# A change to a kernel

A Trainium2 kernel in raw Bass. Each change is traced through the code before it is run; then its result is given, and at the end why.

## The inputs

From the reference program:

~~~python
kernel_name = 'mk_recurrent_d2_jaxref_r8_cbd5b3'
~~~

The reference program's inputs, by name, type and shape:

~~~text
L0_attn_hidden_states: float32 [2, 1024, 128]
L0_attn_Wq: float32 [128, 128]
L0_attn_bq: float32 [128]
L0_attn_Wk: float32 [128, 128]
L0_attn_bk: float32 [128]
L0_attn_Wv: float32 [128, 128]
L0_attn_bv: float32 [128]
L0_attn_Wo: float32 [128, 128]
L0_attn_bo: float32 [128]
L0_attn_rel_emb: float32 [257, 8]
L0_attn_M: float32 [16, 8, 8]
L0_attn_z: float32 [16, 8]
L0_attn_gate_alpha: float32 []
L0_ffn_gate_w: float32 [32, 128]
L0_ffn_gate_bias: float32 [32]
L0_ffn_w_gate: float32 [32, 64, 128]
L0_ffn_w_up: float32 [32, 64, 128]
L0_ffn_w_down: float32 [32, 128, 64]
L0_ffn_sh_gate: float32 [128, 128]
L0_ffn_sh_up: float32 [128, 128]
L0_ffn_sh_down: float32 [128, 128]
L1_attn_Wqkv: float32 [128, 384]
L1_attn_Wproj: float32 [128, 128]
L1_attn_lambda_q1: float32 [64]
L1_attn_lambda_k1: float32 [64]
L1_attn_lambda_q2: float32 [64]
L1_attn_lambda_k2: float32 [64]
L1_ffn_Wqkv: float32 [6, 128, 3072]
L1_ffn_q_scale: float32 [6, 64]
L1_ffn_k_scale: float32 [6, 64]
L1_ffn_Wo: float32 [6, 1024, 128]
L1_ffn_ln_g: float32 [6, 128]
L1_ffn_ln_b: float32 [6, 128]
L1_ffn_W1: float32 [6, 128, 682]
L1_ffn_b1: float32 [6, 682]
L1_ffn_W2: float32 [6, 341, 128]
L1_ffn_b2: float32 [6, 128]
~~~

## The kernel

This version passes the check below. Parts that the changes do not touch are left out, as marked.

~~~python
from contextlib import ExitStack
import concourse.bass as bass
from concourse import mybir
F32 = mybir.dt.float32
BF16 = mybir.dt.bfloat16
ALU = mybir.AluOpType
ACT = mybir.ActivationFunctionType
AX = mybir.AxisListType
P = 128
B, S, D = 2, 1024, 128
T = B * S
NT = T // P
# ... lines 13 to 17 left out
HD = 8
# ... lines 19 to 21 left out
KROWS = NPACK * HD
QPART = (0, 0, 1, 1, 0, 2)
KPART = (0, 1, 0, 1, 2, 0)
# ... lines 25 to 50 left out
    def sb(self, name, shape, dt=F32):
        return self.ctx.enter_context(self.nc.sbuf_tensor(f"{self.name}_{name}", shape, dt))
    def ps(self, name, shape, dt=F32):
# ... lines 54 to 57 left out
    def block(self):
        return self.ctx.enter_context(self.nc.Block())
def stage_norm(nc, name, ident, xT, xnT, x_dram=None, ident_dram=None):
# ... lines 61 to 65 left out
        ps = st.ps("turned", [P, 8, CH])
# ... lines 67 to 69 left out
        block = st.block()
        @block.sync
        def _(sp):
            if x_dram is not None:
                sp.dma_start(ident[:], ident_dram).then_inc(loaded, 16)
                sp.dma_start(x[:], x_dram.rearrange("(n p) d -> p n d", p=P)).then_inc(loaded, 16)
        @block.tensor
        def _(pe):
            if x_dram is not None:
                pe.wait_ge(loaded, 32)
            for n in range(NT):
                src = x[:, n, :] if x_dram is not None else xT[:, n * P:(n + 1) * P]
                mm = pe.transpose(ps[:, n // 4, (n % 4) * P:(n % 4 + 1) * P], src, ident[:])
                if n % 4 == 3:
                    mm.then_inc(tokens_turned, 1)
            pe.wait_ge(normed, 1)
            for n in range(NT):
                mm = pe.transpose(ps[:, 4 + n // 4, (n % 4) * P:(n % 4 + 1) * P], xc[:, n, :], ident[:])
                if n % 4 == 3:
                    mm.then_inc(turned, 1)
        @block.scalar
        def _(act):
            for c in range(NC):
                act.wait_ge(tokens_turned, c + 1)
                if x_dram is not None:
                    dst = xT[:, c * CH:(c + 1) * CH]
                else:
                    dst = x[:, 4 * c:4 * c + 4, :].rearrange("p n d -> p (n d)")
                act.copy(dst, ps[:, c, :]).then_inc(tokens_ready, 1)
            act.wait_ge(var_ready, 1)
            act.activation(small[:, 2, :], small[:, 1, :], ACT.Sqrt).then_inc(std_ready, 1)
# ... lines 101 to 127 left out
def stage_project0(nc, d, xT, xnT, qT, vaug):
    with Stage(nc, "proj0") as st:
# ... lines 130 to 142 left out
        ps = st.ps("qkv", [P, 8, CH])
# ... lines 144 to 147 left out
        block = st.block()
        NLOAD = 9
        @block.sync
        def _(sp):
# ... lines 152 to 176 left out
            for v in range(4):
                sp.wait_ge(split_done, v + 1)
                for blk in range(NPACK):
                    part = (QPART if v == 0 else KPART)[blk]
# ... lines 181 to 213 left out
        def _(act):
            for c in range(NC):
                act.wait_ge(mm_done, 2 * c + 1)
                act.activation(qT[:, c * CH:(c + 1) * CH], ps[:, 2 * (c % 2), :], ACT.Identity,
                               bias=bq[:, 0:1]).then_inc(copied, 1)
                act.wait_ge(mm_done, 2 * c + 2)
                act.activation(kT[:, 0, c * CH:(c + 1) * CH], ps[:, 2 * (c % 2) + 1, :], ACT.Identity,
                               bias=bk[:, 0:1]).then_inc(copied, 1)
            for c in range(NC):
                act.wait_ge(bound_mm, c + 1)
                act.copy(bound[:, c * CH:(c + 1) * CH], ps[0:H0, c, :]).then_inc(bound_ready, 1)
# ... lines 225 to 261 left out
GH = 8
# ... lines 263 to 293 left out
def stage_attention0(nc, d, vaug, ident):
    with Stage(nc, "attn0") as st:
# ... lines 296 to 302 left out
        pr = st.sb("pr", [P, 8, CH])
        vh = st.sb("vh", [P, 2, 2, ST, VW])
        ob = st.sb("ob", [P, 2, CH])
        ps = st.ps("ps", [P, 8, CH])
# ... lines 307 to 317 left out
        qk_done, rel_added, exp_done = st.sem("qk_done"), st.sem("rel_added"), st.sem("exp_done")
        pv_done, out_copied, v_copied, pool_begun = (st.sem("pv_done"), st.sem("out_copied"), st.sem("v_copied"),
                                                     st.sem("pool_begun"))
        block = st.block()
# ... lines 322 to 402 left out
        def _(pool):
            def copy_values(n, slot):
                pool.tensor_copy(vh[:, slot, :, :, 0:HD + 1], vaug[:, bass.ds(2 * n, 2), :, :]).then_inc(v_copied, 1)
            pool.memset(vh[:], 0.0).then_inc(zeroed, 1)
            pool.wait_ge(zeroed, 1)
            copy_values(0, 0)
            copy_values(1, 1)
            with pool.Fori(0, GP * NG // 2 - 1) as i:
                for s in range(2):
                    pool.wait_ge(pv_done, ST * (2 * i + 1 + s) + 2)
                    pool.sem_inc(pool_begun, 1)
                    copy_values(2 * i + 2 + s, s)
        @block.tensor
        def _(pe):
# ... lines 417 to 454 left out
            def windows(g, s, w):
                blk, D_ = w // 3, w % 3
                lo, hi = max(D_ - 1, 0), ST - (1 if D_ == 0 else 0)
                width = (hi - lo) * GH
# ... lines 459 to 491 left out
            def weigh(g, p, J):
# ... lines 493 to 496 left out
                for e in range(2):
                    for c in range(2):
                        quad = 32 * (2 * e + c)
                        mm = pe.matmul(ps[quad:quad + VW, OUT, :], vh[:, p % 2, e, J, :],
                                       pr[:, (4 * J + 2 * e + c) % 8, :], start=(J == 0), stop=(J == ST - 1),
                                       skip_group_check=True, tile_position=(0, quad))
# ... lines 503 to 580 left out
        def _(dve):
# ... lines 582 to 595 left out
            def add_rel(g, p, a):
# ... lines 597 to 605 left out
                dve.tensor_tensor(bank, bank, rel[:, 2 * p + e, J, D_:D_ + count, :].rearrange("p d i -> p (d i)"),
                                  ALU.add).then_inc(rel_added, 1)
            dve.sem_inc(rel_added, 1)
            dve.sem_inc(out_copied, 1)
            dve.sem_inc(stored[0], 16)
            dve.sem_inc(stored[1], 16)
# ... lines 612 to 630 left out
def stage_combine0(nc, d, xT, sT):
    with Stage(nc, "comb0") as st:
        num, den, glob_den = st.sb("num", [P, T]), st.sb("den", [P, T]), st.sb("glob_den", [P, T])
        qT = st.sb("qT", [P, T])
# ... lines 635 to 639 left out
        ps = st.ps("ps", [P, 8, CH])
# ... lines 641 to 645 left out
        block = st.block()
        @block.sync
        def _(sp):
            sp.dma_start(qT[:], d["x_stash"][1]).then_inc(q_back, 16)
            for b in range(B):
                rows = d["o0"][b * H0:(b + 1) * H0, :, :]
                sp.dma_start(num[:, b * S:(b + 1) * S], rows[:, 0:HD, :]).then_inc(sums, 16)
                sp.dma_start(den[:, b * S:(b + 1) * S],
                             rows[:, HD:HD + 1, :].broadcast_to((H0, HD, S))).then_inc(sums, 16)
            for dst, src in ((wo, d["woT"]), (bo, d["bo"]), (mrep, d["mrep"]), (z, d["z"]), (blk, d["headblk"])):
                sp.dma_start(dst[:], src).then_inc(weights, 16)
            sp.dma_start(gate[:, 0:1], d["alpha"].partition_broadcast(P)).then_inc(weights, 16)
            sp.dma_start(xT[:], d["x_stash"][0]).then_inc(x_back, 16)
            sp.wait_ge(x_back, 16)
        @block.scalar
        def _(act):
            act.wait_ge(weights, 16 * 6)
            act.activation(gate[:, 1:2], gate[:, 0:1], ACT.Sigmoid).then_inc(gate_ready, 1)
            act.wait_ge(neg_ready, 1)
            act.activation(neg[:], neg[:], ACT.Exp).then_inc(exp_ready, 1)
            for c in range(NC):
                act.wait_ge(projected, c + 1)
                act.activation(sT[:, c * CH:(c + 1) * CH], ps[:, c, :], ACT.Identity, bias=bo[:, 0:1])
        @block.tensor
        def _(pe):
            pe.wait_ge(blocks_ready, 1)
            for c in range(NC):
                pe.matmul(ps[:, c, :], mblk[:], sig[:, c * CH:(c + 1) * CH], start=True, stop=True)
                mm = pe.matmul(ps[:, 4 + c, :], zblk[:], sig[:, c * CH:(c + 1) * CH], start=True, stop=True)
            mm.then_inc(glob, 1)
            pe.wait_ge(mixed, 1)
            for c in range(NC):
                pe.matmul(ps[:, c, :], wo[:], num[:, c * CH:(c + 1) * CH],
                          start=True, stop=True).then_inc(projected, 1)
        @block.vector
        def _(dve):
            link = Chain(dve, chain)
            dve.wait_ge(q_back, 16)
            dve.tensor_scalar(neg[:], qT[:], 0.0, None, ALU.min).then_inc(neg_ready, 1)
# ... lines 685 to 689 left out
            dve.tensor_tensor(sig[:], sig[:], neg[:], ALU.add).then_inc(blocks_ready, 1)
# ... lines 691 to 702 left out
            dve.scalar_tensor_tensor(num[:], num[:], gate[:, 1:2], glob_den[:], ALU.mult,
                                     ALU.add).then_inc(mixed, 1)
# ... lines 705 to 708 left out
def stage_route(nc, d, xnT):
    with Stage(nc, "route") as st:
# ... lines 711 to 715 left out
        ident = st.sb("ident", [P, P])
        cT = st.sb("cT", [E_, T])
        ps = st.ps("ps", [P, CH])
# ... lines 719 to 721 left out
        block = st.block()
        @block.sync
        def _(sp):
            sp.dma_start(gw[:], d["gate_wT"]).then_inc(loaded, 16)
            sp.dma_start(gb[:], d["gate_bias"].partition_broadcast(P)).then_inc(loaded, 16)
            sp.dma_start(ident[:], d["ident"]).then_inc(loaded, 16)
            sp.wait_ge(copied, 4)
            sp.dma_start(d["combineT"], cT[:]).then_inc(stored, 16)
            sp.wait_ge(stored, 16)
        @block.tensor
        def _(pe):
            pe.wait_ge(loaded, 48)
            for n in range(NT):
                mm = pe.matmul(ps[:, n * E_:(n + 1) * E_], xnT[:, n * P:(n + 1) * P], gw[:], start=True, stop=True)
            mm.then_inc(logits, 1)
            pe.wait_ge(weighted, 1)
            for n in range(NT):
                mm = pe.transpose(psT[:, n // 4, (n % 4) * P:(n % 4 + 1) * P], pick[:, n, :], ident[:])
                if n % 4 == 3:
                    mm.then_inc(turned, 1)
        @block.scalar
        def _(act):
            act.wait_ge(logits, 1)
            act.activation(score[:].rearrange("p a b -> p (a b)"), ps[:], ACT.Sigmoid).then_inc(scored, 1)
            for c in range(4):
                act.wait_ge(turned, c + 1)
                act.copy(cT[:, c * CH:(c + 1) * CH], psT[:, c, :]).then_inc(copied, 1)
# ... lines 749 to 781 left out
def stage_experts(nc, d, xnT, sT, xT):
    NP = E_ // 2
    with Stage(nc, "moe") as st:
# ... lines 785 to 788 left out
        ps = st.ps("ps", [P, 4, CH])
# ... lines 790 to 797 left out
        block = st.block()
        @block.sync
        def _(sp):
            def load(src, slot):
                sp.dma_start(w[:, slot, :, :], src).then_inc(loaded[slot], 16)
            def load_weights(i, slot):
                for e in range(2):
                    row = d["combineT"][bass.ds(2 * i + e, 1), :]
                    sp.dma_start(cb[e * EI:(e + 1) * EI, slot, :],
                                 row.broadcast_to((EI, T))).then_inc(cb_loaded[slot], 16)
# ... lines 808 to 819 left out
        def _(pe):
# ... lines 821 to 826 left out
            def down(slot, c, k, first=False):
                pe.wait_ge(h_scaled, k + 1)
                pe.matmul(acc[:, c, :], w[:, slot, 2, :], h[:, c % 2, :], start=first, stop=False,
                          skip_group_check=True).then_inc(down_done, 1)
# ... lines 831 to 859 left out
        def _(act):
            def silu(c, k):
                act.wait_ge(up_done, k + 1)
                act.wait_ge(h_ready, k + 1)
                act.activation(g[:, c % 2, :], ps[:, 2 * (c % 2), :], ACT.Silu).then_inc(silu_done, 1)
            for c in range(4):
                silu(c, c)
            with act.Fori(0, NP) as i:
                for c in range(4):
                    silu(c, 4 * i + 4 + c)
            for c in range(4):
                act.wait_ge(down_done, 4 * (NP + 1) + 4)
                act.activation(y[:, c * CH:(c + 1) * CH], acc[:, c, :], ACT.Silu).then_inc(out_silu, 1)
        @block.vector
        def _(dve):
# ... lines 875 to 880 left out
            dve.sem_inc(h_ready, 2)
            dve.sem_inc(down_done, 4)
# ... lines 883 to 893 left out
        def _(pool):
            for c in range(4):
                pool.wait_ge(h_ready, c + 3)
                pool.sem_inc(h_scaled, 1)
            with pool.Fori(0, NP // 2) as i:
                for s in range(2):
                    slot = 1 - s
                    pool.wait_ge(cb_loaded[slot], 32 * (i + 1))
                    for c in range(4):
                        k = 4 * (2 * i + 1 + s) + c
                        pool.wait_ge(h_ready, k + 3)
                        pool.tensor_tensor(h[:, c % 2, :], h[:, c % 2, :], cb[:, slot, c * CH:(c + 1) * CH],
                                           ALU.mult).then_inc(h_scaled, 1)
# ... lines 907 to 916 left out
        block = st.block()
        @block.sync
        def _(sp):
            sp.dma_start(m[:], d["negmask"]).then_inc(loaded, 16)
            sp.wait_ge(ready, 1)
            sp.dma_start(d["ones1"], ones[0:1, :]).then_inc(stored, 16)
            for h in range(2):
                sp.dma_start(d["k1"][:, :, B * NK1 + h, :].rearrange("v e s -> (v e) s"), ones[0:3 * HD, :]
                             ).then_inc(stored, 16)
            for h in range(2 * QPK):
                sp.dma_start(d["q1"][:, :, B * NQ1 + h, :].rearrange("v e s -> (v e) s"), ones[0:3 * HD, :]
                             ).then_inc(stored, 16)
            sp.wait_ge(stored, 16 * (3 + 2 * QPK))
        @block.vector
        def _(dve):
            dve.memset(ones[:], 1.0).then_inc(ready, 1)
            dve.tensor_copy(identb[:], ident[:])
            dve.wait_ge(loaded, 16)
            dve.tensor_copy(negmask[:], m[:])
def stage_project1(nc, d, xnT, vaug):
    with Stage(nc, "proj1") as st:
# ... lines 938 to 941 left out
        ps = st.ps("ps", [P, 6, CH])
# ... lines 943 to 947 left out
        block = st.block()
# ... lines 949 to 982 left out
        def _(pe):
            pe.wait_ge(loaded, 16)
            for n in range(NT):
                mm = pe.matmul(pv[:, n // 8, (n % 8) * NV:(n % 8 + 1) * NV], xnT[:, n * P:(n + 1) * P],
                               w[:, 2 * D + NV:2 * D + 2 * NV], start=True, stop=True)
                if n % 8 == 7:
                    mm.then_inc(v_mm, 1)
            k = 0
            for j, (lo, hi) in enumerate(((0, D), (D, 2 * D), (2 * D, 2 * D + NV))):
                for c in range(NC):
                    if k >= 6:
                        pe.wait_ge(mm_used, k - 5)
                    pe.matmul(ps[0:hi - lo, k % 6, :], w[:, lo:hi], xnT[:, c * CH:(c + 1) * CH],
                              start=True, stop=True).then_inc(mm_done, 1)
                    k += 1
        @block.scalar
        def _(act):
# ... lines 1000 to 1003 left out
            for j, rows in enumerate((P, P, NV)):
                for c in range(NC):
                    act.wait_ge(mm_done, k + 1)
                    act.copy(r0[0:rows, j, c * CH:(c + 1) * CH], ps[0:rows, k % 6, :]).then_inc(mm_used, 1)
# ... lines 1008 to 1016 left out
        def _(dve):
            link = Chain(dve, chain)
            dve.memset(vaug[:], 1.0).then_inc(ones_ready, 1)
            for j, rows in enumerate((P, P, NV)):
                dve.wait_ge(mm_used, NC * (j + 1))
                split_parts(link, dve, r0[0:rows, j, :], parts[0:rows, j, 0, :], parts[0:rows, j, 1, :],
                            parts[0:rows, j, 2, :], r1[0:rows, :], r2[0:rows, :])
                dve.sem_inc(split_done, 1)
NLOADS = 3 + 4
def load_packed(eng, dst, src, parts, signal):
    blk = n = 0
    while blk < NPACK:
# ... lines 1029 to 1031 left out
        rows = dst[blk * HD:end * HD]
        eng.dma_start(rows, src[parts[blk]:parts[blk] + end - blk]).then_inc(signal, 16)
# ... lines 1034 to 1039 left out
PRU = 8
OROW = QPK
# ... lines 1042 to 1087 left out
def stage_attention1(nc, d, vaug, ident, identb, negmask):
    NKH = B * NK1
    NB = KROWS + 1
    with Stage(nc, "attn1") as st:
# ... lines 1092 to 1098 left out
        pr = st.sb("pr", [P, PRU, 2, CH])
        vh = st.sb("vh", [P, 2, ST, VW])
        ob = st.sb("ob", [P, 2, CH])
        ps = st.ps("ps", [P, 8, CH])
# ... lines 1103 to 1109 left out
        qk_done, exp_done = st.sem("qk_done"), st.sem("exp_done")
        pv_done, out_copied, begun = st.sem("pv_done"), st.sem("out_copied"), st.sem("begun")
        pool_begun = st.sem("pool_begun")
        block = st.block()
# ... lines 1114 to 1116 left out
        def _(sp):
# ... lines 1118 to 1124 left out
            def load_rows(k, slot):
                for h in range(QPK):
                    row = 64 * (h // 2) + KROWS
# ... lines 1128 to 1136 left out
            for slot in range(2):
                for half in range(2):
                    row = 64 * half + KROWS
                    sp.dma_start(kp[row:row + 1, slot, :], d["ones1"]).then_inc(ones_loaded, 16)
# ... lines 1141 to 1163 left out
        def _(pool):
# ... lines 1165 to 1184 left out
            with pool.Fori(0, NKH // 4) as i:
                for s in range(4):
                    kv = 4 * i + s
                    for a in range(UNITS):
                        if a == 7:
                            pool.wait_ge(pv_done, GROUPS * kv + GROUPS)
                            pool.sem_inc(pool_begun, 1)
                            copy_values(kv + 1, (s + 1) % 2)
                        if a == 10:
                            pool.wait_ge(loaded[(s + 2) % 4], 16 * NLOAD * (i + 1 + (1 if s >= 2 else 0)))
                            pool.sem_inc(pool_begun, 1)
                            turn_heads((s + 2) % 4)
        @block.tensor
        def _(pe):
# ... lines 1199 to 1208 left out
            def max_step(kv, slot, i, first=False):
                kind, p, u = MAX_STEPS[i]
                pos = STEP_POS[i]
                if kind == "turn":
# ... lines 1213 to 1216 left out
                    pe.transpose(ps[0:QPK * ST, MAXB + pos % RING, 0:P], mcol[:].rearrange("p h u -> p (h u)"),
                                 ident[:]).then_inc(rows_turned, 1)
# ... lines 1219 to 1226 left out
                for half in range(2):
                    bank = ps[:, MAXB + (pos + half) % RING, :]
                    rows = halves[half]
# ... lines 1230 to 1233 left out
                    if kind == "diag":
                        for b in range(4):
                            mm = pe.matmul(bank[:, b * P:(b + 1) * P], queries(b // 2, 2 * u + b % 2),
                                           keys(2 * u + b % 2, 2 * u + b % 2 + 1), start=False, stop=True,
                                           skip_group_check=True)
# ... lines 1239 to 1252 left out
            def qk(kv, slot, a):
                p = a // 11
                pe.wait_ge(exp_done, kv * UNITS + a + 1 + UNITS)
# ... lines 1256 to 1258 left out
                for J, c, at in hidden_parts(a):
                    for e in range(2):
                        pe.matmul(ps[:, 2 * (a % 2) + e, at:at + P], identb[:], negmask[:, 0, :], start=first, stop=True,
                                  skip_group_check=True)
                    first = False
                for J, c, at in PAIR_UNITS[a % 11]:
                    tiles = later_tiles(J, c)
                    for e in range(2):
                        rows = halves[e]
# ... lines 1268 to 1271 left out
            def pv(kv, slot, g):
                last = 11 * (g // PIECES) + PV_UNITS[g % PIECES][-1]
                pe.wait_ge(exp_done, kv * UNITS + last + 3 + UNITS)
# ... lines 1275 to 1278 left out
                for i in PV_UNITS[g % PIECES]:
                    unit = (UNITS * slot + 11 * (g // PIECES) + i) % PRU
                    for J, c, at in PAIR_UNITS[i]:
                        tiles = later_tiles(J, c)
                        for e in range(2):
                            quad = 32 * (2 * e + c)
                            mm = pe.matmul(ps[quad:quad + VW, OUT, (4 - tiles) * P:CH], vh[:, slot % 2, J, :],
                                           pr[:, unit, e, at:at + tiles * P], start=(J == 0), stop=(J == ST - 2 + c),
                                           skip_group_check=True, tile_position=(0, quad))
                mm.then_inc(pv_done, 1)
            pe.sem_inc(qk_done, 1)
            pe.sem_inc(pv_done, GROUPS - LATE)
# ... lines 1291 to 1316 left out
        def _(act):
# ... lines 1318 to 1326 left out
            act.sem_inc(exp_done, UNITS + 2)
            act.wait_ge(zeroed, 1)
            negate_rows(0, 0, 0)
            with act.Fori(0, NKH // 4) as i:
                for s in range(4):
                    kv = 4 * i + s
                    for a in range(UNITS):
                        J, c, at = PAIR_UNITS[a % 11][-1]
                        width = at + later_tiles(J, c) * P
# ... lines 1336 to 1339 left out
                        act.activation(pr[:, (UNITS * s + a) % PRU, :, 0:width],
                                       ps[:, 2 * (a % 2):2 * (a % 2) + 2, 0:width], ACT.Exp, scale=SCALE
                                       ).then_inc(exp_done, 1)
# ... lines 1343 to 1350 left out
        def _(dve):
# ... lines 1352 to 1380 left out
            dve.sem_inc(rows_loaded, 16)
            dve.sem_inc(stored[0], 16)
            dve.sem_inc(stored[1], 16)
# ... lines 1384 to 1399 left out
def stage_combine1(nc, d, sT):
    with Stage(nc, "comb1") as st:
# ... lines 1402 to 1406 left out
        ps = st.ps("ps", [P, 4, CH])
# ... lines 1408 to 1412 left out
        block = st.block()
        @block.sync
        def _(sp):
            sp.dma_start(wp[:], d["wproj"]).then_inc(weights, 16)
            for j in range(4):
                sp.dma_start(lam[:, j, :], d["lam"][j].partition_broadcast(P)).then_inc(weights, 16)
            for j in range(2):
                for b in range(B):
                    rows = d["o1"][OROW + b * NQ1:OROW + (b + 1) * NQ1].rearrange("(n j) r s -> j n r s", j=2)[j]
                    sp.dma_start(num[j][:, b * S:(b + 1) * S], rows[:, 0:HD, :]).then_inc(sums[j], 16)
                    sp.dma_start(den[j][:, b * S:(b + 1) * S],
                                 rows[:, HD:HD + 1, :].broadcast_to((NQ1 // 2, HD, S))).then_inc(sums[j], 16)
        @block.scalar
        def _(act):
            act.wait_ge(lam_sum, 1)
            act.activation(lsum[:, 0:2], lsum[:, 0:2], ACT.Exp).then_inc(lam_exp, 1)
            for c in range(NC):
                act.wait_ge(projected, c + 1)
                act.copy(sT[:, c * CH:(c + 1) * CH], ps2[:, c, :])
        @block.tensor
        def _(pe):
            pe.wait_ge(weights, 16 * 5)
            pe.wait_ge(mixed, 4)
            for b in range(B):
                for t in range(ST):
                    rows = num[1][:, b * S + t * P:b * S + (t + 1) * P]
# ... lines 1439 to 1448 left out
        def _(dve):
# ... lines 1450 to 1454 left out
            dve.sem_inc(lam_sum, 1)
# ... lines 1456 to 1474 left out
DH = 64
WIN = 32
GI = 341
GT = (P, P, GI - 2 * P)
QK_SCALE = 8.0
HH = 8
HC = HH * DH
NPAIR = HH // 2
QT = 96
NQT = 11
# ... lines 1485 to 1495 left out
def value_parts(t):
    parts = []
    for q in range(NQT):
        lo, hi = max(q * QT - WIN, t * P), min(q * QT + QT, (t + 1) * P)
        if hi > lo:
            parts.append((q, lo - t * P, lo - (q * QT - WIN), hi - lo))
    return parts
def tiled_count(n, t):
    each = sum(len(value_parts(u)) for u in range(t % 2, NTT, 2))
# ... lines 1505 to 1511 stand in the diff
        w1 = st.sb("w1", [P, 2 * GI])
        w2 = st.sb("w2", [P, 3, P])
        cols_all = st.sb("cols_all", [P, DEPTH, NCOL])
        col = st.sb("col", [P, NCOL])
        rope = st.sb("rope", [P, 4, NTT, DH])
        scales = st.sb("scales", [P, DEPTH, 4, DH])
        tab = st.sb("tab", [P, 4, NTT, DH])
        mean = st.sb("mean", [P, P])
        ones = st.sb("ones", [P, DH])
# ... lines 1521 to 1528 stand in the diff
        rn = st.sb("rn", [P, 2, 2 * HH])
        nq = st.sb("nq", [P, 2, 2, HC])
        qT = st.sb("qT", [P, NPAIR, S])
        kT = st.sb("kT", [P, NPAIR, XW])
        va = st.sb("va", [P, 2, HC])
        v = st.sb("v", [P, NQT, HC])
        pr = st.sb("pr", [P, 2, 2, NPAIR * QT])
        rd = st.sb("rd", [P, NPAIR * QT])
# ... lines 1537 to 1544 left out
        ps = st.ps("ps", [P, 8, CH])
        S_ = st.sem
        loaded_const, const_ready, chain = S_("loaded_const"), S_("const_ready"), S_("chain")
        w_loaded = [S_("w_loaded0"), S_("w_loaded1")]
        ffn_loaded, xs_ready, tab_ready = S_("ffn_loaded"), S_("xs_ready"), S_("tab_ready")
# ... lines 1550 to 1556 stand in the diff
                                                         S_("rd_ready"), S_("o_ready"))
        out_done, x_added = S_("out_done"), S_("x_added")
        xf_ready, mean_done, centered, squared = S_("xf_ready"), S_("mean_done"), S_("centered"), S_("squared")
        var_done, rstd_log, rstd_done = S_("var_done"), S_("rstd_log"), S_("rstd_done")
        scaled, normed = S_("scaled"), S_("normed")
        up_done, gelu_done, h_ready = S_("up_done"), S_("gelu_done"), S_("h_ready")
        down_done, fed, col_ready = S_("down_done"), S_("fed"), S_("col_ready")
        block = st.block()
        SC0, SC1, NUM, DEN, PQ, PK, X0, X1 = range(8)
        def at_least(eng, sem, value):
            if not (isinstance(value, int) and value <= 0):
                eng.wait_ge(sem, value)
# ... lines 1569 to 1576 left out
        @block.sync
        def _(sp):
            sp.dma_start(rope[:], d["rope"]).then_inc(loaded_const, 16)
# ... lines 1580 to 1589 stand in the diff
            def load_ffn(L):
                sp.dma_start(w1[:], d["w1"][bass.ds(L, 1)].rearrange("o p a -> (o p) a")).then_inc(ffn_loaded, 16)
                sp.dma_start(w2[:], d["w2"][bass.ds(L, 1)].rearrange("o p a b -> (o p) a b")
                             ).then_inc(ffn_loaded, 16)
            def tile_values(n, t):
                sp.wait_ge(v_copied, NTT * n + t + 1)
                for q, src, dst, rows in value_parts(t):
                    sp.dma_start(v[dst:dst + rows, q, :], va[src:src + rows, t % 2, :]).then_inc(v_tiled[t % 2], 16)
# ... lines 1598 to 1623 left out
        def _(pe):
            free = [None, None]
            def take(x):
                if free[x] is not None:
# ... lines 1628 to 1649 stand in the diff
                g = NTT * n + t
                if t == 0 and b == 0:
                    pe.wait_ge(w_loaded[h], 16 * L + 16)
                if h == 0 and t % 4 == 0:
                    pe.wait_ge(xs_ready, 4 * L + 2 * b + t // 4 + 1)
                for i in range(2):
                    at_least(pe, rope_done, 2 * g - 1 + i)
# ... lines 1657 to 1664 left out
                free[0] = (v_copied, g + 1)
            def weigh(n, j, s):
                a = NQT * n + s
                width = tile_width(s)
                slot = (j + s) % 2
                pe.wait_ge(exp_done, a + 1)
                at_least(pe, o_ready, a)
                for e in range(2):
                    mm = pe.matmul(ps[e * DH:(e + 1) * DH, DEN, 0:NPAIR * QT], ones[:], pr[:, slot, e, :], start=True,
                                   stop=True, tile_position=(0, e * DH), skip_group_check=True)
                mm.then_inc(den_done, 1)
                t = (QT * s + width - 1) // P
                for u in range(max(t - 1, 0), t + 1):
                    pe.wait_ge(v_tiled[u % 2], 16 * tiled_count(n, u))
                for p in range(NPAIR):
# ... lines 1680 to 1694 left out
            def project_out(n, h, e):
                width = out_width(e)
                slot = 2 * (e % 2) * QT
                take(1)
                pe.wait_ge(o_ready, NQT * n + min(2 * e + 2, NQT))
# ... lines 1700 to 1714 left out
            def up(k, c, L, rotated):
                pe.wait_ge(normed, k + 1)
                pe.wait_ge(ffn_loaded, 32 * L + 32)
                for t in range(3):
# ... lines 1719 to 1723 left out
                    rows, lo, bank = GT[t], t * P, (X0, PQ, X0)[t]
# ... lines 1725 to 1794 left out
            weigh(n - 1, 3, NQT - 1)
            for s in range(6):
                if s < 2:
                    project_out(n - 1, 1, OUTS - 2 + s)
                feed_step(s, DEPTH - 1, 2 * DEPTH - 1, NTT * n)
# ... lines 1800 to 1808 stand in the diff
                    act.wait_ge(projected, 2 * g + 1 + i)
                    at_least(act, ss_ready, 2 * g - 1 + i)
                    act.activation(sq[:, i, :], ps[:, PQ + i, :], ACT.Square).then_inc(sq_done, 1)
# ... lines 1812 to 1818 left out
            def invert(n, s):
                a = NQT * n + s
                act.wait_ge(den_done, a + 1)
                act.activation(rd[:], ps[:, DEN, 0:NPAIR * QT], ACT.Ln).then_inc(rd_log, 1)
                act.wait_ge(rd_log, a + 1)
                act.activation(rd[:], rd[:], ACT.Exp, scale=-1.0).then_inc(rd_ready, 1)
            def roots(n, t):
# ... lines 1826 to 1829 left out
                act.activation(rn[:, t % 2, :], rn[:, t % 2, :], ACT.Ln, bias=floor[:, 1:2],
                               scale=2.0 ** 16).then_inc(rn_log, 1)
# ... lines 1832 to 1845 left out
            def deviations(k, c):
# ... lines 1847 to 1849 left out
                act.activation(rstd[:, c, :], rstd[:, c, :], ACT.Exp, scale=-0.5).then_inc(rstd_done, 1)
            def gelus(k):
                for t in range(3):
                    act.wait_ge(up_done, 3 * k + t + 1)
                    rows, bank = GT[t], (X1, PK, X1)[t]
                    act.activation(gl[0:rows, t, :], ps[0:rows, bank, :], ACT.Gelu,
                                   bias=col[0:rows, C_GATE + t:C_GATE + t + 1]).then_inc(gelu_done, 1)
# ... lines 1857 to 1867 left out
            def run(n, L, j, first=False, last=False):
                h, b = j // 2, j % 2
                feeding = (j == 3 or j == 0) and not first
                if first:
                    for t in range(3):
                        squares(0, t)
                        copy_v(0, t)
                        if t < 2:
# ... lines 1876 to 1882 stand in the diff
                        invert(n - 1, NQT - 1)
                    if s - 1 in PROJ_AT:
                        roots(n, PROJ_AT[s - 1])
# ... lines 1886 to 1893 left out
                    if s in PROJ_AT:
                        squares(n, PROJ_AT[s])
                        copy_v(n, PROJ_AT[s])
# ... lines 1897 to 1902 stand in the diff
                        center_squares(2 * (2 * L + b), 0)
                    if h == 1 and s == 9:
                        deviations(2 * (2 * L + b), 0)
# ... lines 1906 to 1908 left out
            invert(4 * DEPTH - 1, NQT - 1)
# ... lines 1910 to 1912 left out
        def _(dve):
            link = Chain(dve, chain)
            def rotate(n, t):
                g = NTT * n + t
                slot = t % 2
                for i in range(2):
                    dve.wait_ge(sq_done, 2 * g + 1 + i)
                    at_least(dve, nq_ready, 2 * g - 2)
                    product = ps[:, PQ + i, :].rearrange("p (h z e) -> p h z e", z=2, e=DH // 2)
                    table = [tab[:, 2 * i + k, t, :].rearrange("p (z e) -> p z e", z=2).unsqueeze(1).broadcast_to(
                        (P, HH, 2, DH // 2)) for k in range(2)]
                    out = [t12[:, slot, i, k, :].rearrange("p (h z e) -> p h z e", z=2, e=DH // 2) for k in range(2)]
                    dve.tensor_tensor(out[0], product, table[0], ALU.mult)
# ... lines 1926 to 1931 stand in the diff
                dve.wait_ge(num_done, a + 1)
                dve.wait_ge(rd_ready, a + 1)
                dve.tensor_tensor(o[:, :, (s % 4) * QT:(s % 4) * QT + width],
                                  ps[:, NUM, 0:NPAIR * QT].rearrange("p (a c) -> p a c", c=QT)[:, :, 0:width],
                                  rd[:].rearrange("p (a c) -> p a c", c=QT)[:, :, 0:width],
                                  ALU.mult).then_inc(o_ready, 1)
            def add_out(n, b, e):
                lo, width = b * S + 2 * e * QT, out_width(e)
                dve.wait_ge(out_done, OUTS * n + e + 1)
                at_least(dve, x_added, OUTS * n + e)
                dve.tensor_tensor(yT[:, lo:lo + width], yT[:, lo:lo + width], ps[:, X1, 0:width],
                                  ALU.add).then_inc(x_added, 1)
            def shifted(dst, b, c, signal):
# ... lines 1945 to 1948 left out
                dve.tensor_copy(dst[DH:P, skip:CH], src[DH:P, lo - 1 + skip:lo + CH - 1]).then_inc(signal, 1)
# ... lines 1950 to 1956 left out
            def normalize(k, c):
# ... lines 1958 to 1961 left out
                dve.tensor_scalar(xn[:, c, :], xn[:, c, :], col[:, C_G:C_G + 1], col[:, C_B:C_B + 1], ALU.mult,
                                  ALU.add).then_inc(normed, 1)
            def gate(k):
                for t in range(3):
                    rows, bank = GT[t], (X0, PQ, X0)[t]
                    dve.wait_ge(gelu_done, 3 * k + t + 1)
                    dve.scalar_tensor_tensor(hid[0:rows, t, :], ps[0:rows, bank, :], col[0:rows, C_A + t:C_A + t + 1],
                                             gl[0:rows, t, :], ALU.add, ALU.mult).then_inc(h_ready, 1)
            def feed(k, b, c):
# ... lines 1971 to 1973 left out
                dve.scalar_tensor_tensor(yT[:, lo:lo + CH], ps[:, X0, :], col[:, C_B2:C_B2 + 1], yT[:, lo:lo + CH],
                                         ALU.add, ALU.add).then_inc(fed, 1)
# ... lines 1976 to 2001 left out
            def run(n, L, j, first=False, last=False):
                h, b = j // 2, j % 2
                feeding = (j == 3 or j == 0) and not first
                if first:
# ... lines 2006 to 2011 stand in the diff
                        outputs(n - 1, NQT - 1)
                    if s in PROJ_AT:
# ... lines 2014 to 2028 left out
                    if j == 1 and s == 0:
                        dve.tensor_copy(col[:], cols_all[:, bass.ds(L, 1), :].rearrange("p o a -> p (o a)")
                                        ).then_inc(col_ready, 1)
# ... lines 2032 to 2039 stand in the diff
            dve.memset(eps[:], LN_EPS)
            dve.memset(ln256[:], 8 * LN2)
# ... lines 2042 to 2044 left out
            dve.sem_inc(const_ready, 1)
# ... lines 2046 to 2060 left out
        def _(pool):
            def combine(g, slot):
                for i in range(2):
                    pool.wait_ge(rope_done, 2 * g + 1 + i)
                    pool.tensor_tensor(t12[:, slot, i, 0, :], t12[:, slot, i, 0, :], t12[:, slot, i, 1, :],
                                       ALU.add).then_inc(summed, 1)
# ... lines 2067 to 2082 left out
def build(nc, d):
    with ExitStack() as ctx:
        def scope():
            stack = ExitStack()
            return stack, lambda n, s, t=F32: stack.enter_context(nc.sbuf_tensor(n, s, t))
        sb = lambda n, s, t=F32: ctx.enter_context(nc.sbuf_tensor(n, s, t))
        ident = sb("ident", [P, P])
        xnT = sb("xnT", [P, T])
        values, sv = scope()
        with values:
            vaug = sv("vaug", [P, B * H0, ST, HD + 1])
            inner, si = scope()
            with inner:
                xT, qT = si("xT", [P, T]), si("qT", [P, T])
# ... lines 2097 to 2100 left out
        with outer:
# ... lines 2102 to 2105 left out
            stage_norm(nc, "norm1", ident, xT, xnT)
            inner, si = scope()
            with inner:
                vaug1 = si("vaug1", [P, (B * NK1 + 1) * ST, HD + 1])
                identb, negmask = si("identb", [P, P], BF16), si("negmask", [P, 2, P], BF16)
                stage_masks(nc, d, ident, identb, negmask)
                stage_project1(nc, d, xnT, vaug1)
# ... lines 2113 to 2130 stand in the diff
        block = st.block()
        @block.sync
        def _(sp):
            sp.dma_start(d["xs_stash"][0], xT[:]).then_inc(stored, 16)
            sp.dma_start(d["xs_stash"][1], sT[:]).then_inc(stored, 16)
            sp.wait_ge(stored, 32)
def stage_final(nc, d, ident, yT):
    with Stage(nc, "final") as st:
# ... lines 2139 to 2142 left out
        ps = st.ps("ps", [P, 4, CH])
        silu_done, chain, ready, turned, copied, stored = (st.sem("silu_done"), st.sem("chain"), st.sem("ready"),
                                                           st.sem("turned"), st.sem("copied"), st.sem("stored"))
        block = st.block()
        @block.scalar
        def _(act):
            for c in range(NC):
                cols = slice(c * CH, (c + 1) * CH)
                act.activation(g[:, cols], yT[:, cols], ACT.Silu).then_inc(silu_done, 1)
            for c in range(NC):
                act.wait_ge(turned, c + 1)
                act.copy(x[:, 4 * c:4 * c + 4, :].rearrange("p a b -> p (a b)"), ps[:, c, :]).then_inc(copied, 1)
        @block.vector
        def _(dve):
            link = Chain(dve, chain)
            dve.wait_ge(back, 32)
            for c in range(NC):
                cols = slice(c * CH, (c + 1) * CH)
                dve.wait_ge(silu_done, c + 1)
                link(dve.tensor_tensor(g[:, cols], g[:, cols], sT[:, cols], ALU.mult))
                dve.tensor_tensor(g[:, cols], g[:, cols], xT[:, cols], ALU.add).then_inc(ready, 1)
        @block.tensor
        def _(pe):
            for n in range(NT):
                if n % 4 == 0:
                    pe.wait_ge(ready, n // 4 + 1)
                mm = pe.transpose(ps[:, n // 4, (n % 4) * P:(n % 4 + 1) * P], g[:, n * P:(n + 1) * P], ident[:])
                if n % 4 == 3:
                    mm.then_inc(turned, 1)
        @block.sync
        def _(sp):
            sp.dma_start(xT[:], d["xs_stash"][0]).then_inc(back, 16)
            sp.dma_start(sT[:], d["xs_stash"][1]).then_inc(back, 16)
            out = d["out"].rearrange("(n p) d -> p n d", p=P)
            for c in range(NC):
                sp.wait_ge(copied, c + 1)
                sp.dma_start(out[:, 4 * c:4 * c + 4, :], x[:, 4 * c:4 * c + 4, :]).then_inc(stored, 16)
            sp.wait_ge(stored, 16 * NC)
def host_arrays(inputs):
# ... lines 2182 to 2213 left out
    half = np.arange(0, DH, 2, dtype=np.float32)
# ... lines 2215 to 2218 left out
    scale = base[None, :] ** ((pos - S // 2) / np.float32(WIN // 2))[:, None]
    scale = np.concatenate([scale, scale], -1)
    sign = np.where(np.arange(DH) < DH // 2, np.float32(-1), np.float32(1))
    cos, sin = np.cos(freqs), np.sin(freqs) * sign
    tables = np.stack([cos * scale, sin * scale, cos * (1 / scale), sin * (1 / scale)]).astype(np.float32)
    a["rope"] = c(tables.reshape(4, NTT, P, DH).transpose(2, 0, 1, 3))
    other = (np.arange(DH) + DH // 2) % DH
    qs, ks = g["L1_ffn_q_scale"], g["L1_ffn_k_scale"]
    a["qk_scales"] = c(np.stack([qs, qs[:, other], ks, ks[:, other]], axis=1).reshape(-1))
    behind = np.arange(P)[:, None] - np.arange(QT)[None, :]
    seen = (behind >= 0) & (behind <= WIN)
    seen = np.stack([seen, seen & (np.arange(P)[:, None] >= WIN)], axis=1)
    a["band"] = c(np.tile(np.where(seen, np.float32(0), np.float32(-1e30)), (1, 1, NPAIR)))
    wqkv = g["L1_ffn_Wqkv"].reshape(DEPTH, P, 3, 2, HC).transpose(0, 3, 1, 2, 4).reshape(2 * DEPTH, P, 3 * HC)
    wo = g["L1_ffn_Wo"].reshape(2 * DEPTH, NPAIR, P, P).transpose(0, 2, 1, 3).reshape(2 * DEPTH, P, NPAIR * P)
    a["w_half"] = c(np.concatenate([wqkv, wo], axis=2))
    a["w1"] = g["L1_ffn_W1"]
    w2 = np.zeros((DEPTH, 3 * P, P), np.float32)
    w2[:, :GI] = g["L1_ffn_W2"]
    a["w2"] = c(w2.reshape(DEPTH, 3, P, P).transpose(0, 2, 1, 3))
    col = np.zeros((DEPTH, P, NCOL), np.float32)
# ... lines 2240 to 2276 left out
~~~

## The check

Each version is built for the chip and then run in the instruction-level simulator with its race detector on. The run must end, and the outputs must be finite and agree with the reference within bounds. A version can fail by a data race, a semaphore race, a deadlock, NaN or inf, wrong values, a read of memory that it has not written, or a refusal by the build. The simulator fills memory that was never written with NaN and refuses most reads of bytes that still belong to an earlier tile. The race detector takes semaphore waits and drains, with what follows from them, as order. Queue order serves between TensorE's matmuls and transposes, except in the row-tile case below; on another engine it does not order a compute instruction's write after an earlier compute instruction's read, whatever the distance. It also counts as data races, when nothing orders them, two engines on one PSUM bank and 32-partition quadrant, reads included; two matmuls from different row tiles of one tiling mode into one bank and quadrant; and two Pool instructions in which different Q7 cores both read or both write the same 16 partitions, the cores being counted from each operand's start partition. A wait on an engine's compute instruction covers its earlier compute instructions. Most reads of SBUF or PSUM bytes last written under another tensor's name are refused, padding included.

## Change 1, to the kernel above

~~~diff
--- before.py
+++ after.py
@@ -1505,7 +1505,7 @@
     return each * n + sum(len(value_parts(u)) for u in range(t % 2, t + 1, 2))
 def tile_width(t):
     return min(QT, S - t * QT)
-def stage_transformer(nc, d, ident, identb, yT):
+def stage_transformer(nc, d, ident, yT):
     with Stage(nc, "tr") as st:
         xs = st.sb("xs", [P, B, XW])
         w = st.sb("w", [P, 2, 3 * HC + NPAIR * P])
@@ -1521,8 +1521,7 @@
         eps = st.sb("eps", [P, 1])
         ln256 = st.sb("ln256", [P, 1])
         floor = st.sb("floor", [P, 2])
-        band32 = st.sb("band32", [P, 2, 2, NPAIR * QT])
-        band = st.sb("band", [P, 2, 2, NPAIR * QT], BF16)
+        band = st.sb("band", [P, 2, NPAIR * QT])
         sq = st.sb("sq", [P, 2, HC])
         t12 = st.sb("t12", [P, 2, 2, 2, HC])
         ss = st.sb("ss", [P, 2, 2 * HH])
@@ -1550,7 +1549,7 @@
         projected, sq_done, rope_done = S_("projected"), S_("sq_done"), S_("rope_done")
         ss_ready, rn_over, rn_log, rn_ready = S_("ss_ready"), S_("rn_over"), S_("rn_log"), S_("rn_ready")
         summed, nq_ready, turned, qk_ready = S_("summed"), S_("nq_ready"), S_("turned"), S_("qk_ready")
-        scores_done, exp_done, scores_begun = S_("scores_done"), S_("exp_done"), S_("scores_begun")
+        scores_done, exp_done, masked = S_("scores_done"), S_("exp_done"), S_("masked")
         v_done, v_copied = S_("v_done"), S_("v_copied")
         v_tiled = [S_("v_tiled0"), S_("v_tiled1")]
         den_done, num_done, rd_log, rd_ready, o_ready = (S_("den_done"), S_("num_done"), S_("rd_log"),
@@ -1580,10 +1579,7 @@
             sp.dma_start(scales[:].rearrange("p l k e -> p (l k e)"),
                          d["qk_scales"].partition_broadcast(P)).then_inc(loaded_const, 16)
             sp.dma_start(cols_all[:], d["col"].rearrange("l p a -> p l a")).then_inc(loaded_const, 16)
-            sp.dma_start(band32[:, 0, :, :], d["band"]).then_inc(loaded_const, 16)
-            for half in range(2):
-                sp.dma_start(band32[half * DH:(half + 1) * DH, 1, :, :], d["band"][(1 - half) * DH:(2 - half) * DH]
-                             ).then_inc(loaded_const, 16)
+            sp.dma_start(band[:], d["band"]).then_inc(loaded_const, 16)
             def load_half(L, h):
                 sp.dma_start(w[:, h, :], d["w_half"][bass.ds(2 * L + h, 1)].rearrange("o p a -> (o p) a")
                              ).then_inc(w_loaded[h], 16)
@@ -1628,22 +1624,14 @@
                     at_least(pe, *free[x])
             def scores(n, s):
                 width = tile_width(s)
-                at_least(pe, exp_done, NQT * n + s)
+                at_least(pe, masked, NQT * n + s)
                 tile = (QT * s + width - 1) // P
                 pe.wait_ge(qk_ready, 2 * (NTT * n + tile) + 2)
-                pe.sem_inc(scores_begun, 1)
-                for e in range(2):
-                    for half in range(2):
-                        row, out = half * DH, (half ^ e) * DH
-                        pe.matmul(ps[out:out + DH, SC0 + e, 0:NPAIR * QT], identb[row:row + DH, row:row + DH],
-                                  band[row:row + DH, e, 1 if s == 0 else 0, :], start=True, stop=True,
-                                  tile_position=(row, out), skip_group_check=True)
                 for p in range(NPAIR):
                     for e in range(2):
                         rows = slice(e * DH, (e + 1) * DH)
                         mm = pe.matmul(ps[:, SC0 + e, p * QT:p * QT + width], kT[rows, p, s * QT:s * QT + P],
-                                       qT[rows, p, s * QT:s * QT + width], start=False, stop=True,
-                                       skip_group_check=True)
+                                       qT[rows, p, s * QT:s * QT + width], start=True, stop=True)
                 mm.then_inc(scores_done, 1)
             def project(n, L, j, t):
                 h, b = j // 2, j % 2
@@ -1800,9 +1788,9 @@
         @block.scalar
         def _(act):
             def exps(n, j, s):
-                act.wait_ge(scores_done, NQT * n + s + 1)
-                act.activation(pr[:, (j + s) % 2, :, :], ps[:, SC0:SC0 + 2, 0:NPAIR * QT], ACT.Exp,
-                               scale=QK_SCALE).then_inc(exp_done, 1)
+                act.wait_ge(masked, NQT * n + s + 1)
+                act.activation(pr[:, (j + s) % 2, :, :], pr[:, (j + s) % 2, :, :], ACT.Exp, scale=QK_SCALE
+                               ).then_inc(exp_done, 1)
             def squares(n, t):
                 g = NTT * n + t
                 for i in range(2):
@@ -1876,7 +1864,6 @@
                             roots(0, t)
                     copy_turned(0, 0)
                 for s in range(NQT):
-                    exps(n, j, s)
                     if s:
                         invert(n, s - 1)
                     elif not first:
@@ -1897,6 +1884,7 @@
                     if s in PROJ_NEXT_AT and not last:
                         squares(n + 1, PROJ_NEXT_AT[s])
                         copy_v(n + 1, PROJ_NEXT_AT[s])
+                    exps(n, j, s)
                     if feeding:
                         feed_step(s, 2 * L if j == 3 else 2 * L - 1)
                     if h == 1 and s == 8:
@@ -1926,6 +1914,11 @@
                     dve.tensor_tensor(out[1], product[:, :, ::-1, :], table[1], ALU.mult).then_inc(rope_done, 1)
                     dve.tensor_reduce(ss[:, slot, i * HH:(i + 1) * HH], sq[:, i, :].rearrange("p (h e) -> p h e", e=DH),
                                       AX.X, ALU.add).then_inc(ss_ready, 1)
+            def mask(n, j, s):
+                dve.wait_ge(scores_done, NQT * n + s + 1)
+                seen = band[:, 1 if s == 0 else 0, :].unsqueeze(1).broadcast_to((P, 2, NPAIR * QT))
+                dve.tensor_tensor(pr[:, (j + s) % 2, :, :], ps[:, SC0:SC0 + 2, 0:NPAIR * QT], seen, ALU.add
+                                  ).then_inc(masked, 1)
             def outputs(n, s):
                 a = NQT * n + s
                 width = tile_width(s)
@@ -2006,6 +1999,7 @@
                     for t in range(3):
                         rotate(0, t)
                 for s in range(NQT):
+                    mask(n, j, s)
                     if s:
                         outputs(n, s - 1)
                     elif not first:
@@ -2032,8 +2026,7 @@
                         dve.wait_ge(col_ready, L + 1)
                     if j == 3 and s == 7 and not last:
                         scale_tables(L + 1)
-            dve.wait_ge(loaded_const, 96)
-            link(dve.tensor_copy(band[:], band32[:]))
+            dve.wait_ge(loaded_const, 64)
             dve.memset(xs[:], 0.0)
             dve.memset(xf[:], 0.0)
             dve.memset(ones[:], 1.0)
@@ -2113,18 +2106,8 @@
                 stage_attention1(nc, d, vaug1, ident, identb, negmask)
             stage_combine1(nc, d, sT)
             stage_stash(nc, d, xT, sT)
-        inner, si = scope()
-        with inner:
-            identb = si("identb2", [P, P], BF16)
-            stage_ident(nc, ident, identb)
-            stage_transformer(nc, d, ident, identb, xnT)
+        stage_transformer(nc, d, ident, xnT)
         stage_final(nc, d, ident, xnT)
-def stage_ident(nc, ident, identb):
-    with Stage(nc, "ident") as st:
-        block = st.block()
-        @block.vector
-        def _(dve):
-            dve.tensor_copy(identb[:], ident[:])
 def stage_stash(nc, d, xT, sT):
     with Stage(nc, "stash") as st:
         stored = st.sem("stored")
~~~

### Trace

1. The diff, hunk by hunk.
 - The signature of `stage_transformer` loses `identb`.
 - `band32` (fp32 `[P,2,2,384]`) and `band` (bf16) become one fp32 `band` of `[P,2,384]`.
 - Semaphore `scores_begun` goes and `masked` comes.
 - Three band loads become one.
 - `scores` waits on `masked` instead of `exp_done`, loses its identity matmuls, and its QK matmuls now have `start=True`.
 - `exps` waits on `masked` and works in place on `pr`.
 - The `exps` call moves later in the ScalarE step.
 - A new VectorE `mask` adds `band` to banks SC0 and SC1 and writes `pr`. It is called first in each VectorE step.
 - The `loaded_const` wait falls from 96 to 64.
 - `identb2` and `stage_ident` go.

2. Load count. The loads on `loaded_const` are `rope`, `scales`, `cols_all` and `band`, so 4 × 16 = 64. The old count was 3 + 1 + 2 = 6 loads, 96, which matches the old constant. A wait for 64 is therefore the full sum, and no partial mix of DMA increments can reach it. VectorE makes this wait before any `mask`, so `band` is ordered before its reads.

3. Band shapes. The host array is `np.tile(where(seen), (1,1,NPAIR))` on `[P,2,96]`, giving `[128,2,384]`, equal to `band[:]`. Index 1 carries the extra `>= WIN` condition and is taken at s = 0, as before. `unsqueeze(1).broadcast_to((P,2,384))` gives both e the same mask. Scores have keys on partitions and query p*96+c on columns, and `behind` is key minus query, so the orientation agrees. The old half-swapped copy only served the tiled matmuls.

4. Legality of the add. Inputs are `ps[:, SC0:SC0+2, 0:384]` and `band`: one PSUM tensor and one SBUF tensor, fp32, with output to SBUF. The Trainium skill's PSUM page allows VectorE at most one PSUM tensor input, which holds. The two-bank span is the same shape the old ScalarE read used. All operands start at partition 0.

5. PSUM bits. Each QK matmul is now alone in its columns with `start=True, stop=True`. The PSUM page says the first flag clears bits over the whole bank but leaves data, so p = 1 does not disturb the data of p = 0, and nothing accumulates afterwards. e = 0 uses rows 0-63 and writes SC0; e = 1 uses rows 64-127 and writes SC1. Different row tiles therefore never share a bank.

6. Partial tile. At s = 10, width = 1024 - 960 = 64. Columns p*96+64..95 of each bank are not written in that trip, though the mask matmul used to overwrite them. Could `mask` read garbage there? At s = 9 the width is 96, so those columns hold the raw scores of tile 9, written under the same tensor. The add leaves them as ordinary masked scores of tile 9, and their exponentials give a positive denominator. `outputs` writes only `0:width`. The first trip, s = 0, writes all 384 columns. Finite values, no NaN, and no unwritten read.

7. Order on SC0/SC1. `mask(n,s)` waits `scores_done >= 11n+s+1`; `scores(n,s)` waits `masked >= 11n+s`. For n = 0: scores(0) waits 0 and is skipped, mask(0) waits 1 and raises `masked` to 1, and scores(1) waits 1. At s = 10 the PE waits 10. At n = 1, s = 0 it waits 11, the total after mask(0,10). ScalarE no longer touches these banks in `exps`. PE and VectorE alternate, so no bank conflict follows.

8. Order on `pr`. `mask(n,s)` overwrites slot (j+s)%2, last used by tile s-2. Is the PE read finished, and the in-place Exp too? In step s-1 VectorE ran `outputs(n, s-2)`, which waits `num_done`. That covers the whole `weigh` of s-2, which itself waited `exp_done` of s-2. For s = 5, outputs(3) precedes mask(5). For s = 0 of the next run, `outputs(n, 9)` ran in step 10. Parity alternates over the boundary: j=0, s=10 gives 0; j=1, s=0 gives 1; j=3, s=10 gives 1; j=0, s=0 gives 0. Both hazards are closed by semaphores and do not rest on queue order.

9. Order of Exp. `exps` waits `masked >= 11n+s+1` and so sees this tile's add. `weigh` waits `exp_done >= a+1`, now raised after the in-place write. Since `pr` is both input and output with identical patterns, each element is read before its own write.

10. Deadlock by the moved `exps`. In step s ScalarE now does `invert(s-1)`, roots, squares and `copy_v` first. `invert(s-1)` needs `den_done` from `weigh(s-1)`, which needs Exp s-1 of the previous step. `squares` needs `projected`, from a projection in step s. Would the PE need Exp s before that projection? Most of the PE loop is left out, but the printed tail runs `weigh(n - 1, 3, NQT - 1)` after the loop, so weighing lags by one step and Exp s is needed only in step s+1. No cycle is visible.

11. Deadlock by `mask` at the head of VectorE. At the start VectorE does rotate(0,0..2), then mask(0), which needs scores(0) and `qk_ready >= 2`. ScalarE reaches `copy_turned(0, 0)` after squares and roots 0 and 1. Rotate(0,2) waits `nq_ready >= 2`, and roots(0,0) is ahead of squares(0,2). No normalisation of q and k stands later on VectorE before that point in the printed lines. In later steps the old `exps(s)` already needed scores(s) at the head of ScalarE's step, so tiles were ready from earlier steps.

12. Removed names. `identb` had its printed uses only in the removed matmuls, and `scores_begun` likewise; other uses would be in left-out lines. `stage_masks`, `stage_attention1` keep their own `identb`. SBUF use shrinks by 6144 bytes per partition plus the identity. One `link` call disappears; it covered only the band copy.

13. Numerics. -1e30 plus a score, scaled by 8, is -8e30, finite, and Exp gives 0. Unmasked entries gain an exact 0. Forecast: the version runs through. The riskiest access is VectorE's overwrite of `pr`, closed by the `num_done` wait in `outputs(n, s - 2)`; the small remaining doubt is the PE and VectorE step order in left-out lines.

Verdict before the run: it passes the check (chance of passing: 90 in 100).

### Result

The version passed the check. It also gave the right result on a Trainium2 chip.

## Why change 1 passed

A near version produced NaN or inf:

~~~text
NonfiniteError: dt.float32@tr_ps_set:[[4096, 128], [512, 2], [1, 384]]_acted has 783 nonfinite elements, 0.7965087890625%
~~~

From that version to this one (the hunks that bear on the fault; 4 others are left out):

~~~diff
--- before.py
+++ after.py
@@ -1789,7 +1789,7 @@
         def _(act):
             def exps(n, j, s):
-                act.wait_ge(scores_done, NQT * n + s + 1)
-                act.activation(pr[:, (j + s) % 2, :, :], ps[:, SC0:SC0 + 2, 0:NPAIR * QT], ACT.Exp,
-                               scale=QK_SCALE).then_inc(exp_done, 1)
+                act.wait_ge(masked, NQT * n + s + 1)
+                act.activation(pr[:, (j + s) % 2, :, :], pr[:, (j + s) % 2, :, :], ACT.Exp, scale=QK_SCALE
+                               ).then_inc(exp_done, 1)
             def squares(n, t):
                 g = NTT * n + t
@@ -1916,8 +1916,8 @@
                                       AX.X, ALU.add).then_inc(ss_ready, 1)
             def mask(n, j, s):
-                dve.wait_ge(exp_done, NQT * n + s + 1)
-                part = pr[:, (j + s) % 2, :, :]
+                dve.wait_ge(scores_done, NQT * n + s + 1)
                 seen = band[:, 1 if s == 0 else 0, :].unsqueeze(1).broadcast_to((P, 2, NPAIR * QT))
-                dve.tensor_tensor(part, part, seen, ALU.min).then_inc(masked, 1)
+                dve.tensor_tensor(pr[:, (j + s) % 2, :, :], ps[:, SC0:SC0 + 2, 0:NPAIR * QT], seen, ALU.add
+                                  ).then_inc(masked, 1)
             def outputs(n, s):
                 a = NQT * n + s
@@ -2212,5 +2212,5 @@
     seen = (behind >= 0) & (behind <= WIN)
     seen = np.stack([seen, seen & (np.arange(P)[:, None] >= WIN)], axis=1)
-    a["band"] = c(np.tile(np.where(seen, np.finfo(np.float32).max, np.float32(0)), (1, 1, NPAIR)))
+    a["band"] = c(np.tile(np.where(seen, np.float32(0), np.float32(-1e30)), (1, 1, NPAIR)))
     wqkv = g["L1_ffn_Wqkv"].reshape(DEPTH, P, 3, 2, HC).transpose(0, 3, 1, 2, 4).reshape(2 * DEPTH, P, 3 * HC)
     wo = g["L1_ffn_Wo"].reshape(2 * DEPTH, NPAIR, P, P).transpose(0, 2, 1, 3).reshape(2 * DEPTH, P, NPAIR * P)
~~~

The easiest place to break is the order of masking and Exp. In the passing version `mask` reads `ps[:, SC0:SC0 + 2, 0:NPAIR * QT]` and adds `seen` with `ALU.add`. Only then does `exps`, after `act.wait_ge(masked, NQT * n + s + 1)`, run `ACT.Exp` with `scale=QK_SCALE`. Hidden pairs carry -1e30, so Exp sees about -8e30 and gives 0.

The near version ran Exp straight on the raw PSUM scores and clamped afterwards with `ALU.min` against 0 or the largest float. The message names the Exp result of the `ps` read: 128 × 2 × 384 = 98304 elements, of which 783 (0.7965 %) are nonfinite. The later `ALU.min` could not help, because the check refuses the nonfinite result of Exp itself. The elements are very likely hidden pairs: the passing version exponentiates the same seen scores plus 0 and stays finite. That rule comes from the check and the message.

The other risks close as well. `mask` reuses a `pr` slot only after `outputs` of two tiles before waited on `num_done`. At the last tile, width 64, the leftover columns hold tile 9's scores and are masked again. Each PE write of SC0 and SC1 after the first tile waits for `masked`.

The trace in hindsight. Step 13 decided it, with step 9 for the order of add and Exp. Step 13 showed hidden entries reaching Exp as -8e30, but did not ask how large the raw hidden scores are, which is what the near version exposed. Steps 7 and 8 closed the bank and slot hazards with printed waits. Steps 10 and 11 rested partly on left-out PE and ScalarE lines, step 10 inferring the one-step lag of `weigh` from the printed tail. Step 12 left other uses of the removed names to unseen lines. The pass settles those doubts: no deadlock, and no missing name.

To carry over. When a mask moves between engines or becomes a separate step around Exp, check that it is applied before Exp, since a clamp afterwards leaves an overflowing intermediate that this check refuses. Then check the waits that protect the buffer the mask now writes.
